# A change to a kernel

A Trainium2 kernel in raw Bass. Each change is traced through the code before it is run; then its result is given, and at the end why.

## The inputs

From the reference program:

~~~python
kernel_name = 'mk_flamingo_gated_d1_seqx_r4_7b7fe6'
~~~

The reference program's inputs, by name, type and shape:

~~~text
x: float32 [2, 1024, 256]
ctx_768: float32 [2, 154, 192]
g_xattn: float32 [1]
g_ffn: float32 [1]
L0_xattn_Wq: float32 [256, 1024]
L0_xattn_Wk: float32 [192, 1024]
L0_xattn_Wv: float32 [192, 1024]
L0_xattn_Wo: float32 [1024, 256]
L0_xattn_bo: float32 [256]
L0_ffn_ln_gamma: float32 [256]
L0_ffn_ln_beta: float32 [256]
L0_ffn_router_w: float32 [8, 256]
L0_ffn_gate_up_w: float32 [8, 1024, 256]
L0_ffn_down_w: float32 [8, 256, 512]
~~~

## The kernel

This version passes the check below. Parts that the changes do not touch are left out, as marked.

~~~python
from contextlib import ExitStack
import concourse.bass as bass
from concourse import mybir
ALU = mybir.AluOpType
ACT = mybir.ActivationFunctionType
F32 = mybir.dt.float32
F32R = mybir.dt.float32r
BF16 = mybir.dt.bfloat16
I32 = mybir.dt.int32
U32 = mybir.dt.uint32
U16 = mybir.dt.uint16
AX_X = mybir.AxisListType.X
P = 128
# ... lines 14 to 19 left out
def pick(buf, t):
    if isinstance(t, int):
        return buf[:, t, :]
    return buf[:, bass.ds(t, 1), :].rearrange("p a d -> p (a d)")
# ... lines 24 to 27 left out
def gated_xattn_moe(nc, x, ctxT, g_x, g_f, Wq, Wk, Wv, Wo, bo, gamma, beta, rwT, guT, dnT, out):
    B, SEQ, D = x.shape
    CD, NKB = ctxT.shape[1], ctxT.shape[2]
    INNER = Wq.shape[1]
    DH = 64
    H = INNER // DH
    E = rwT.shape[1]
    FF2 = guT.shape[2]
    FF = FF2 // 2
    N = B * SEQ
    NT = N // P
    CK = CD // 2
    KD = D // P
    KF = FF // P
    HQ = 4
    UPT = H // HQ
    TPI, GPI = 4, 2
    UPI = UPT * TPI
    NI = NT // TPI
# ... lines 47 to 50 left out
    PW = HQ * NKB
    NBLK = -(-PW // P)
    LASTB = PW - (NBLK - 1) * P
    pieces = [(b, j) for b in range(NBLK) for j in range(HQ) if j * NKB < min((b + 1) * P, PW) and (j + 1) * NKB > b * P]
    blk_cols = [[k for k, pc in enumerate(pieces) if pc[0] == b] for b in range(NBLK)]
    VC = len(pieces) * DH
    REG = N + P
    MT = (2 * N - E) // P + E
    DUMMY = E * REG
    RW = D + 1
# ... lines 61 to 67 stand in the diff
        def sem(name):
            return ctx.enter_context(nc.semaphore(name))
        bank = [ctx.enter_context(nc.psum_tensor(f"bank{n}", [P, 512], F32)) for n in range(8)]
        S_BANK, TA, TB, O_BANK, M_BANK = bank[0:2], bank[2], bank[3], bank[4:6], bank[6:8]
# ... lines 72 to 79 stand in the diff
            s[name] = sem("s_" + name)
        for name, n in dict(stat1=2, stat2=2, xin=2, xq_in=2, xfT_sb=2, ot_hi=2, x_in=4, scores=2, smax=2, exp=2, o_sb=2, ot_ps=2, ot_sb=2, proj=5, proj_hi=5, proj_sb=5).items():
            s[name] = [sem(f"s_{name}{k}") for k in range(n)]
        ident = sb("ident", [P, P])
        gx = sb("gx", [P, 1]); gf = sb("gf", [P, 1])
        tgx = sb("tgx", [P, 1]); tgf = sb("tgf", [P, 1])
        table = sb("table", [P, 2, MT], U16)
        order = sb("order", [P, E], U16)
        with ExitStack() as fctx:
            def fsb(name, shape, dt=F32):
                return fctx.enter_context(nc.sbuf_tensor(name, shape, dt))
# ... lines 91 to 112 left out
        CHUNKS = [(gu_raw, gu_hi, gu_lo, 0), (gu_raw, gu_hi, gu_lo, CHUNK), (dn_raw, dn_hi, dn_lo, 0)]
        def split_high(act, rank, n):
            raw, hi, _, col = CHUNKS[n]
# ... lines 116 to 122 left out
        with ExitStack() as actx:
            def asb(name, shape, dt=F32):
                return actx.enter_context(nc.sbuf_tensor(name, shape, dt))
            wq_hi = asb("wq_hi", [P, KD, INNER], F32R)
            wq_lo = asb("wq_lo", [P, KD, INNER], F32R)
            wo_hi = asb("wo_hi", [P, INNER // P, D], F32R)
            wo_lo = asb("wo_lo", [P, INNER // P, D], F32R)
            k_hi = asb("k_hi", [P, H // 2, B, 2 * NKB], F32R)
            k_lo = asb("k_lo", [P, H // 2, B, 2 * NKB], F32R)
            vdiag = asb("vdiag", [P, B, H // HQ, VC])
# ... lines 133 to 137 left out
            with ExitStack() as early:
                wk = early.enter_context(nc.sbuf_tensor("wk", [CK, 2, INNER], F32))
                wq_raw = early.enter_context(nc.sbuf_tensor("wq_raw", [P, KD, INNER], F32))
# ... lines 141 to 144 left out
            before = asb("before", [P, P], BF16)
            ones = asb("ones", [P, P], BF16)
            neg_half = asb("neg_half", [P, 8])
            eps = asb("eps", [P, 8])
            tie_rank = asb("tie_rank", [P, TPI, E])
            region0 = asb("region0", [P, TPI, E])
            token_no = asb("token_no", [P, NT], I32)
            bo_b = asb("bo_b", [P, D]); gamma_b = asb("gamma_b", [P, D]); beta_b = asb("beta_b", [P, D])
            rw = asb("rw", [P, KD, E])
            x1 = asb("x1", [P, NT, D])
            base_cnt = asb("base_cnt", [P, E])
# ... lines 156 to 163 left out
            with ExitStack() as early:
                ctx_pad = early.enter_context(nc.sbuf_tensor("ctx_pad", [CK, B, 2, P + NKB + P], F32))
                wv = early.enter_context(nc.sbuf_tensor("wv", [CK, 2, INNER], F32))
                wo_raw = early.enter_context(nc.sbuf_tensor("wo_raw", [P, INNER // P, D], F32))
            stat_b = asb("stat_b", [P, 2, TPI, 6]); mv_b = asb("mv_b", [P, 2, TPI, 2])
            vare_b = asb("vare_b", [P, 2, TPI]); rstd_b = asb("rstd_b", [P, 2, TPI])
            xin = asb("xin", [P, TPI, D]); out0 = asb("out0", [P, TPI, D]); xf = asb("xf", [P, TPI, D])
            xfT = asb("xfT", [P, TPI * KD, P])
            lg = asb("lg", [P, TPI, E]); lmax = asb("lmax", [P, TPI]); lsh = asb("lsh", [P, TPI, E]); ex = asb("ex", [P, TPI, E])
# ... lines 173 to 181 stand in the diff
            slot_no = asb("slot_no", [P, MT]); past = asb("past", [P, MT, E]); within = asb("within", [P, MT, E])
            rank_j = asb("rank_j", [P, MT]); row_j = asb("row_j", [P, MT]); none_left = asb("none_left", [P, MT])
            block = actx.enter_context(nc.Block())
            JOB_SLOT = {0: 0, 1: 1, 2: 2, 4: 3, 5: 4}
            JOB_BANK = [0, 1, 0, 0, 1]
            FIRST_BANK = [0, 1, 0, 1, 0]
            TURN, LOGIT, COUNT = 9, 10, 14
            LG0 = 2 * P
            def tile_at(i, n):
                k, r = divmod(n, TPI)
                return (r // 2) * (SEQ // P) + 2 * (i + k) + r % 2
            def two_tiles(i, b):
                first = b * (SEQ // P) + 2 * (i - 1)
                return x1[:, first:first + 2, :] if isinstance(i, int) else x1[:, bass.ds(first, 2), :]
            def four(i):
                first = 2 * (i - 1)
                two = slice(first, first + 2) if isinstance(i, int) else bass.ds(first, 2)
# ... lines 199 to 204 stand in the diff
                    sp.dma_start(ctx_pad[:, b, :, P:P + NKB], ctxT[b].rearrange("(c p) k -> p c k", p=CK)).then_inc(s["ctx_in"], 16)
                sp.dma_start(wk[:, :, :], Wk.rearrange("(c p) n -> p c n", p=CK)).then_inc(s["wk_in"], 16)
# ... lines 207 to 214 stand in the diff
                sp.dma_start(wo_raw[:, :, :], Wo.rearrange("(c p) n -> p c n", p=P)).then_inc(s["wo_in"], 16)
# ... lines 216 to 226 stand in the diff
                sp.wait_ge(s["pos_ps"], NI)
                for rank in range(2):
                    if rank > 0:
                        sp.wait_ge(s["w_in"], 32 * rank)
                    load_weights(sp, rank)
            @block.gpsimd
            def _(pool):
                nc.gpsimd.memset(ctx_pad[:, :, :, 0:P], 0.0)
                nc.gpsimd.memset(ctx_pad[:, :, :, P + NKB:], 0.0).then_inc(s["const"], 1)
# ... lines 236 to 242 left out
                nc.gpsimd.iota(tie_rank[:, :, :], [[0, TPI], [-1, E]], base=E, channel_multiplier=0, allow_small_or_imprecise_dtypes=True)
                nc.gpsimd.iota(region0[:, :, :], [[0, TPI], [REG, E]], base=0, channel_multiplier=0, allow_small_or_imprecise_dtypes=True)
                nc.gpsimd.drain()
                nc.gpsimd.affine_select(out=ident[:, :], in_=ident[:, :], compare_op=ALU.not_equal, fill=1.0,
# ... lines 247 to 253 stand in the diff
                    g = GPI * i + par
                    pool.wait_ge(s["xstat"], g + 1)
# ... lines 256 to 268 stand in the diff
                def add_bias(i, gl):
                    pool.wait_ge(s["xn"], GPI * i + gl + 1)
                    for j in range(2):
# ... lines 272 to 277 left out
                for c in range(4):
                    part = slice(2 * c, 2 * c + 2)
# ... lines 280 to 291 stand in the diff
                    two, shape = slice(2 * b, 2 * b + 2), [P, 2, D]
                    nc.gpsimd.tensor_tensor(xin[:, two, :], two_tiles(i, b), mv_b[:, 0, two, 0:1].to_broadcast(shape), ALU.subtract)
                    nc.gpsimd.drain()
                    nc.gpsimd.tensor_tensor(xin[:, two, :], xin[:, two, :], rstd_b[:, 0, two].unsqueeze(2).to_broadcast(shape), ALU.mult).then_inc(s["xin"][b], 1)
                def second_norm(i, b):
                    route_rstd(i, 1, b)
                    for j in (2 * b, 2 * b + 1):
                        nc.gpsimd.tensor_scalar(xf[:, j, :], xin[:, j, :], mv_b[:, 1, j, 0:1], rstd_b[:, 1, j:j + 1], ALU.subtract, ALU.mult)
                    nc.gpsimd.drain()
                    two, shape = slice(2 * b, 2 * b + 2), [P, 2, D]
# ... lines 302 to 309 stand in the diff
                            if k == 0 and j == 0:
# ... lines 311 to 324 stand in the diff
                    if behind:
                        first_norm(i, 0)
                    if more:
                        rstd_step(i + 1, 0)
                    if behind:
                        first_norm(i, 1)
                        second_norm(i, 0)
                        second_norm(i, 1)
                    if more:
                        add_bias(i + 1, 0)
# ... lines 335 to 358 stand in the diff
                pe.wait_ge(s["wk_in"], 16)
                for m in range(H // 2):
                    if m >= 4:
                        pe.wait_ge(s["k_lo"], m - 3)
# ... lines 363 to 367 left out
                def group_job(g, par, k, banks, free):
                    at = M_BANK[banks[k]]
                    free()
                    if k == 0:
                        pe.wait_ge(s["xn"], g + 1)
                        if isinstance(g, int) and g == 0:
                            pe.wait_ge(s["const"], 2)
                        for j in range(2):
                            for c in range(KD):
                                last = nc.tensor.transpose(at[:, (2 * j + c) * P:(2 * j + c + 1) * P],
                                                           xn[:, par, j, c * P:(c + 1) * P], ident[:, :])
                    else:
                        if k == 1:
                            pe.wait_ge(s["proj_sb"][0], g + 1)
                        for m in range(2):
                            pair = 2 * (k - 1) + m
                            cols = slice(pair * P, (pair + 1) * P)
                            n = 0
                            for c in range(KD):
                                for w, v in ((wq_hi, xT_hi), (wq_lo, xT_hi), (wq_hi, xT_lo)):
                                    last = nc.tensor.matmul(at[:, m * GT:(m + 1) * GT], w[:, c, cols], v[:, c, :],
                                                            start=(n == 0), stop=(n == 5))
                                    n += 1
                    last.then_inc(s["proj"][k], 1)
                def scores(i, u):
                    par, w = (u // 8) % 2, u % 8
                    for hf in range(2):
                        at_least(pe, s["exp"][hf], UPI * i + u)
                        if w < UPT and hf == 0:
                            pe.wait_ge(s["proj_sb"][w + 1], GPI * i + u // 8 + 1)
                        pair = (u % UPT) * 2 + hf
                        tok = ((u // UPT) % 2) * P
                        n = 0
                        for q, k in ((q_hi, k_hi), (q_hi, k_lo), (q_lo, k_hi)):
                            last = nc.tensor.matmul(S_BANK[hf][:, 0:2 * NKB], q[par][:, pair, tok:tok + P], k[:, pair, par, :],
                                                    start=(n == 0), stop=(n == 2))
                            n += 1
                        last.then_inc(s["scores"][hf], 1)
                        yield
                def transpose_probs(i, u):
# ... lines 408 to 411 left out
                    for b in range(NBLK):
                        rows = P if b < NBLK - 1 else LASTB
# ... lines 414 to 418 left out
                def attend(i, u, waits=False):
# ... lines 420 to 429 left out
                    for b in range(NBLK):
                        rows = P if b < NBLK - 1 else LASTB
# ... lines 432 to 438 left out
                def transpose_out(i, u):
                    half = (u % UPT) // 2
# ... lines 441 to 493 left out
                def slot(i, u):
                    first = isinstance(i, int) and i == 0
# ... lines 496 to 501 left out
                    if not first and u == LOGIT + 1:
                        pe.wait_ge(s["lg_read"], i)
                    if not first and u == COUNT + 1:
                        pe.wait_ge(s["pos_read"], i)
# ... lines 506 to 511 left out
                    if w in JOB_SLOT and not (last and u >= 8):
                        k = JOB_SLOT[w]
                        def free():
                            if k == 0:
                                pe.wait_ge(s["proj_sb"][3], g)
                            elif k in (1, 4):
                                at_least(pe, s["y_sb"], TPI * i + u // UPT - 1)
                            else:
                                pe.wait_ge(s["proj_sb"][k - 1 if k == 3 else 0], g + 1)
                        group_job(g, par, k, JOB_BANK, free)
                    if w % UPT == UPT - 1 and not (first and u < UPT):
                        if not (last and u >= 8):
                            pe.wait_ge(s["proj_sb"][1 if w == 3 else 4], g + 1)
                        at_least(pe, s["y_sb"], TPI * i + u // UPT - 1)
                        project_out(i, u)
                    if not (first and u == 0):
# ... lines 528 to 546 stand in the diff
                        for a in range(2):
                            blk, j = pieces[2 * m + a]
                            lo = P + blk * P - j * NKB
                            for c in range(2):
                                last = nc.tensor.matmul(at[:, :].rearrange("p (g a d) -> p g a d", g=H // HQ, a=2)[:, :, a, :],
                                                        ctx_pad[:, b, c, lo:lo + P],
# ... lines 553 to 560 stand in the diff
                    for u in range(UPI):
                        slot(i, u)
                for u in range(UPI):
# ... lines 564 to 568 left out
                project_out(NI, 3)
                turn_features(NI)
                router_logits(NI)
# ... lines 572 to 580 stand in the diff
                        half = slice(a * DH, (a + 1) * DH)
                        last = nc.scalar.activation(k_hi[half, m, :, a * NKB:(a + 1) * NKB],
                                                    bank[m % 4][half, 0:B * NKB].rearrange("p (b k) -> p b k", b=B), ACT.Copy, scale=SCALE)
                    last.then_inc(s["k_hi"], 1)
                def high_part(g, k, banks, par):
                    act.wait_ge(s["proj"][k], g + 1)
                    at = M_BANK[banks[k]]
                    if k == 0:
                        last = nc.scalar.copy(xT_hi[:, :, :].rearrange("p c (j t) -> p j c t", j=2),
                                              at[:, :].rearrange("p (j c t) -> p j c t", j=2, c=KD))
                    else:
                        last = nc.scalar.copy(q_hi[par][:, 2 * k - 2:2 * k, :].rearrange("p m t -> p (m t)"), at[:, :])
                    last.then_inc(s["proj_hi"][k], 1)
# ... lines 594 to 604 left out
                def transposed_out(i, u):
                    half = (u % UPT) // 2
                    act.wait_ge(s["ot_ps"][half], TPI * i + u // UPT)
                    nc.scalar.copy(oT_hi[:, 4 * half:4 * half + 4, :].rearrange("p c t -> p (c t)"), O_BANK[half][:, :]).then_inc(s["ot_hi"][half], 1)
                def turned_features(i):
                    act.wait_ge(s["xfT_ps"], 2 * i - 1)
                    nc.scalar.copy(xfT[:, 0:4, :].rearrange("p c t -> p (c t)"), TA[:, :]).then_inc(s["xfT_sb"][0], 1)
                def router_exp(i):
                    act.wait_ge(s["lsh"], i)
                    nc.scalar.activation(ex[:, :, :], lsh[:, :, :], ACT.Exp).then_inc(s["ex"], 1)
                def slot(i, u):
                    first = isinstance(i, int) and i == 0
# ... lines 617 to 622 left out
                    nc.scalar.copy(pT[u % 2][:, 0:3, :].rearrange("p b t -> p (b t)"), TA[:, 0:3 * P]).then_inc(s["ptA_sb"], 1)
                    next(ahead, None)
                    if u % 2 == 0 and not (first and u < UPT):
                        transposed_out(i, u)
                    w, g = u % 8, GPI * i + u // 8 + 1
                    if w in JOB_SLOT and not (last and u >= 8):
# ... lines 629 to 635 stand in the diff
                        pass
                for u in range(UPI):
                    slot(0, u)
# ... lines 639 to 641 left out
                for u in range(UPI):
                    slot(NI - 1, u)
                transposed_out(NI, 0)
# ... lines 645 to 650 stand in the diff
            def _(dve):
                v = nc.vector
# ... lines 653 to 661 stand in the diff
                    for j in range(2):
                        nc.vector.bn_stats(stat6[:, par, j, :], pick(x1, tile_at(i, 2 * gl + j)))
                    nc.vector.drain()
                    for j in range(2):
                        last = nc.vector.bn_aggr(mv[:, par, j, :], stat6[:, par, j, :])
                    last.then_inc(s["xstat"], 1)
                def normalise(i, gl):
                    par = gl % 2
                    dve.wait_ge(s["xrstd"], GPI * i + gl + 1)
# ... lines 671 to 674 left out
                def low_part(g, k, banks, par):
                    dve.wait_ge(s["proj_hi"][k], g + 1)
                    at = M_BANK[banks[k]]
                    if k == 0:
                        last = nc.vector.tensor_tensor(xT_lo[:, :, :].rearrange("p c (j t) -> p j c t", j=2),
                                                       at[:, :].rearrange("p (j c t) -> p j c t", j=2, c=KD),
                                                       xT_hi[:, :, :].rearrange("p c (j t) -> p j c t", j=2).bitcast(F32), ALU.subtract)
                    else:
                        queries = slice(2 * k - 2, 2 * k)
                        last = nc.vector.tensor_tensor(q_lo[par][:, queries, :].rearrange("p m t -> p (m t)"), at[:, :],
                                                       q_hi[par][:, queries, :].rearrange("p m t -> p (m t)").bitcast(F32), ALU.subtract)
                    last.then_inc(s["proj_sb"][k], 1)
                def maxima(i, u):
                    for hf in range(2):
                        dve.wait_ge(s["scores"][hf], UPI * i + u + 1)
# ... lines 690 to 692 left out
                def scale_out(i, u):
                    half = (u % UPT) // 2
# ... lines 695 to 698 left out
                    nc.vector.tensor_tensor(o_sb[:, half * 512:(half + 1) * 512].rearrange("p (h d) -> p h d", h=8),
                                            O_BANK[half][:, :].rearrange("p (h d) -> p h d", h=8),
                                            rsum[:, :].unsqueeze(2).to_broadcast([P, 8, DH]), ALU.mult).then_inc(s["o_sb"][half], 1)
                def residual_group(i, u):
                    return GPI * i + (u // UPT - 1) // 2
                def transposed_out(i, u):
                    half = (u % UPT) // 2
                    part = slice(4 * half, 4 * half + 4)
                    dve.wait_ge(s["ot_hi"][half], TPI * i + u // UPT)
                    nc.vector.tensor_tensor(oT_lo[:, part, :].rearrange("p c t -> p (c t)"), O_BANK[half][:, :],
                                            oT_hi[:, part, :].rearrange("p c t -> p (c t)").bitcast(F32), ALU.subtract).then_inc(s["ot_sb"][half], 1)
                def add_residual(i, u):
                    dve.wait_ge(s["y"], TPI * i + u // UPT)
                    dve.wait_ge(s["xres"], residual_group(i, u) + 1)
                    tile = pick(x1, tile_at(i, u // UPT - 1))
                    nc.vector.scalar_tensor_tensor(tile, M_BANK[1][:, 0:D], tgx[:, 0:1], tile, ALU.mult, ALU.add).then_inc(s["y_sb"], 1)
                def over_experts(ap):
                    return ap.unsqueeze(2).to_broadcast([P, TPI, E])
                def block_stats(i, j):
                    v.drain()
                    v.bn_stats(stat_b[:, 0, j, :], pick(x1, tile_at(i, j - TPI)))
                    v.drain()
                    last = v.bn_aggr(mv_b[:, 0, j, :], stat_b[:, 0, j, :])
                    if j % 2 == 1:
                        last.then_inc(s["stat1"][j // 2], 1)
                def norm_stats(i, b):
                    dve.wait_ge(s["xin"][b], i)
                    for j in (2 * b, 2 * b + 1):
                        v.bn_stats(stat_b[:, 1, j, :], xin[:, j, :])
                    v.drain()
# ... lines 729 to 734 stand in the diff
                def turned_features(i):
                    dve.wait_ge(s["xfT_ps"], 2 * i)
                    v.tensor_copy(xfT[:, 4:8, :].rearrange("p c t -> p (c t)"), TB[:, :]).then_inc(s["xfT_sb"][1], 1)
                def clamped_logits(i):
                    dve.wait_ge(s["logits"], i)
                    v.tensor_scalar(lg[:, :, :], TB[:, LG0:LG0 + TPI * E].rearrange("p (t e) -> p t e", t=TPI), CLAMP, -CLAMP, ALU.min, ALU.max).then_inc(s["lg_read"], 1)
                def shifted_logits(i):
                    v.drain()
                    then(v.tensor_reduce(lmax[:, :], lg[:, :, :], AX_X, ALU.max))
                    v.tensor_tensor(lsh[:, :, :], lg[:, :, :], over_experts(lmax[:, :]), ALU.subtract).then_inc(s["lsh"], 1)
                def router_probs(i):
                    dve.wait_ge(s["ex"], i)
# ... lines 747 to 761 left out
                        v.tensor_tensor(chosen[:, :, :], pick1[:, 0, :, :], pick1[:, 1, :, :], ALU.add).then_inc(s["chosen"], 1)
                def count_rows(i):
# ... lines 764 to 766 left out
                    v.drain()
                    v.tensor_tensor(base_cnt[:, :], base_cnt[:, :], TB[:, LG0 + TPI * E:LG0 + (TPI + 1) * E], ALU.add).then_inc(s["pos_read"], 1)
                def number_rows(i):
# ... lines 770 to 772 left out
                    v.tensor_copy(row[:, :, :], rowf[:, :, :]).then_inc(s["row_sb"], 1)
# ... lines 774 to 789 left out
                    if u == COUNT + 1:
                        number_rows(i)
# ... lines 792 to 797 stand in the diff
                    next(ahead, None)
                    if not first and u == LOGIT + 1:
# ... lines 800 to 802 left out
                    if u % 2 == 1 and not (first and u < 2):
                        scale_out(i, u - 2)
# ... lines 805 to 817 stand in the diff
                        block_stats(i, u // UPT + 2)
                    if w == 2 and not last:
                        token_stats(i + 1, u // 8)
                    if w == 7 and not last:
# ... lines 822 to 852 stand in the diff
                    dve.wait_ge(s["x_in"][n], 16)
                for u in range(UPI):
                    slot(0, u)
                with dve.Fori(1, NI - 1) as i:
                    for u in range(UPI):
# ... lines 858 to 871 stand in the diff
                shifted_logits(NI)
                router_probs(NI)
                choose(NI, 0)
                choose(NI, 1)
# ... lines 876 to 885 stand in the diff
                then(v.tensor_scalar(tiles[:, :], cnti[:, :], 1, None, ALU.max))
                then(v.scalar_tensor_tensor(key[:, :], tiles[:, :], float(E), expert_no[:, :], ALU.mult, ALU.subtract))
# ... lines 888 to 893 left out
                v.tensor_copy(order[:, :], order_f[:, :]).then_inc(s["order"], 1)
# ... lines 895 to 916 left out
        def _(sp):
# ... lines 918 to 942 left out
        def _(pool):
# ... lines 944 to 973 left out
        def _(pe):
# ... lines 975 to 1043 left out
        def _(act):
# ... lines 1045 to 1089 left out
        def _(dve):
# ... lines 1091 to 1095 left out
            def gated(i, p):
# ... lines 1097 to 1127 left out
def kernel(**inputs):
# ... lines 1129 to 1137 left out
    B, SEQ, D = laid['x'].shape
# ... lines 1139 to 1148 left out
~~~

## The check

Each version is built for the chip and then run in the instruction-level simulator with its race detector on. The run must end, and the outputs must be finite and agree with the reference within bounds. A version can fail by a data race, a semaphore race, a deadlock, NaN or inf, wrong values, a read of memory that it has not written, or a refusal by the build. The simulator fills memory that was never written with NaN and refuses most reads of bytes that still belong to an earlier tile. The race detector takes semaphore waits and drains, with what follows from them, as order. Queue order serves between TensorE's matmuls and transposes, except in the row-tile case below; on another engine it does not order a compute instruction's write after an earlier compute instruction's read, whatever the distance. It also counts as data races, when nothing orders them, two engines on one PSUM bank and 32-partition quadrant, reads included; two matmuls from different row tiles of one tiling mode into one bank and quadrant; and two Pool instructions in which different Q7 cores both read or both write the same 16 partitions, the cores being counted from each operand's start partition. A wait on an engine's compute instruction covers its earlier compute instructions. Most reads of SBUF or PSUM bytes last written under another tensor's name are refused, padding included.

## Change 1, to the kernel above

~~~diff
--- before.py
+++ after.py
@@ -61,7 +61,7 @@
     RT = 2 * N // P // E
     LOOPS = MT // RT
     CHUNK = KF * D
-    FIRST_CHUNKS = [(), (), (0, 1), (2,)]
+    FIRST_CHUNKS = [(), (0,), (1,), (2,)]
     with ExitStack() as ctx:
         def sb(name, shape, dt=F32):
             return ctx.enter_context(nc.sbuf_tensor(name, shape, dt))
@@ -72,8 +72,8 @@
         queue = nc.dram_tensor("expert_queue", [E * REG + P, RW], F32)
         s = {}
         for name in ("const ctx_in wk_in wv_in wq_in wo_in small_in ffn_in tanh wq_hi wq_lo kp k_hi k_lo vp vdone "
-                     "out0 out0_q xf xfT_ps logits lg_read lsh ex chosen pos_ps pos_read row_sb rows_q "
-                     "k_zero zero pads order zero_q wo_split "
+                     "out0 out0_q xf xfT_ps logits lg_read lsh ex chosen pos_ps pos_read row_sb rows_q gated pads_q "
+                     "k_zero zero pads order rs zero_q wo_split "
                      "ptA ptB ptA_sb ptB_sb pv y y_sb "
                      "xstat xrstd xn xres "
                      "w_in w_hi w_lo eT_ps eT_hi eT_lo e_gate e_silu e_up e_hid e_hT_ps e_hT_hi e_hT_lo e_y e_ysb e_tok e_idx e_add").split():
@@ -173,9 +173,9 @@
             esum = asb("esum", [P, TPI]); erec = asb("erec", [P, TPI]); pr = [asb(f"pr{n}", [P, TPI, E]) for n in range(2)]
             gate = asb("gate", [P, 2, TPI]); pick1 = asb("pick1", [P, 2, TPI, E]); top = asb("top", [P, TPI, E]); topm = asb("topm", [P, TPI])
             chosen = asb("chosen", [P, TPI, E], BF16)
-            pos = asb("pos", [P, TPI, E]); posm = asb("posm", [P, 2, TPI, E]); rowf = asb("rowf", [P, 2, TPI]); row = asb("row", [P, 2, TPI], U32)
+            pos = asb("pos", [P, TPI, E]); posm = asb("posm", [P, 2, TPI, E]); rowf = asb("rowf", [P, 2, TPI]); row = asb("row", [P, 2, TPI], U32); row_at = asb("row_at", [P, 2, TPI], U32); no_shift = asb("no_shift", [P, 2], U32)
             rows = asb("rows", [P, 2, TPI, RW])
-            padf = asb("padf", [P, E]); pad = asb("pad", [P, E], U32); lane = asb("lane", [P, 1]); zrow = asb("zrow", [P, RW])
+            padf = asb("padf", [P, E]); pad = asb("pad", [P, E], U16); zrow = asb("zrow", [P, RW])
             cnt1 = asb("cnt1", [P, E]); cnti = asb("cnti", [P, E], I32); tiles = asb("tiles", [P, E]); key = asb("key", [P, E])
             rank_e = asb("rank_e", [P, E]); order_f = asb("order_f", [P, E]); start = asb("start", [P, E]); end = asb("end", [P, E])
             expert_no = asb("expert_no", [P, E]); ahead_of = asb("ahead_of", [P, E, E]); at_rank = asb("at_rank", [P, E, E])
@@ -199,6 +199,7 @@
                 return x1[:, :, :].rearrange("p (b t) d -> p b t d", b=B)[:, :, two, :]
             def halves(buf):
                 return buf.rearrange("p (b t) d -> p b t d", b=B)
+            zero_keys = ((slice(DH, P), slice(0, NKB)), (slice(0, DH), slice(NKB, 2 * NKB)))
             @block.sync
             def _(sp):
                 for b in range(B):
@@ -207,8 +208,8 @@
                 for n in (0, 2, 1, 3):
                     sp.dma_start(x1[:, 4 * n:4 * n + 4, :], x.rearrange("b (t p) d -> p (b t) d", p=P)[:, 4 * n:4 * n + 4, :]).then_inc(s["x_in"][n], 16)
                     if n == 0:
+                        sp.dma_start(wv[:, :, :], Wv.rearrange("(c p) n -> p c n", p=CK)).then_inc(s["wv_in"], 16)
                         sp.dma_start(wq_raw[:, :, :], Wq.rearrange("(c p) n -> p c n", p=P)).then_inc(s["wq_in"], 16)
-                        sp.dma_start(wv[:, :, :], Wv.rearrange("(c p) n -> p c n", p=CK)).then_inc(s["wv_in"], 16)
                 for dst, src in ((gx, g_x), (gf, g_f), (bo_b, bo), (gamma_b, gamma), (beta_b, beta)):
                     sp.dma_start(dst[:, :], src.partition_broadcast(P)).then_inc(s["small_in"], 16)
                 sp.dma_start(rw[:, :, :], rwT.rearrange("(c p) e -> p c e", p=P)).then_inc(s["small_in"], 16)
@@ -216,11 +217,19 @@
                 sp.wait_ge(s["zero"], 1)
                 sp.dma_start(queue[DUMMY:DUMMY + P, :], zrow[:, :]).then_inc(s["zero_q"], 16)
                 sp.dma_start(out[N:N + P, :], zrow[:, 0:D]).then_inc(s["zero_q"], 16)
-                with sp.Fori(0, NI) as i:
+                def send_output(i):
                     sp.wait_ge(s["out0"], i + 1)
                     for b in range(B):
                         dst = out[bass.ds((b * (SEQ // P) + 2 * i) * P, 2 * P), :].rearrange("(t p) d -> p t d", p=P)
                         sp.dma_start(dst, out0[:, 2 * b:2 * b + 2, :]).then_inc(s["out0_q"], 16)
+                with sp.Fori(0, NI - 1) as i:
+                    send_output(i)
+                sp.wait_ge(s["pads"], 1)
+                for e in range(E):
+                    first = sp.value_load(pad[0:1, e:e + 1], min_val=0, max_val=DUMMY - (TPI + 1) * P)
+                    sp.dma_start(queue[bass.ds(first, (TPI + 1) * P), :].rearrange("(a p) d -> p a d", p=P),
+                                 zrow[:, :].unsqueeze(1).to_broadcast([P, TPI + 1, RW])).then_inc(s["pads_q"], 16)
+                send_output(NI - 1)
                 sp.wait_ge(s["out0_q"], 32 * NI)
                 sp.wait_ge(s["zero_q"], 32)
                 sp.wait_ge(s["order"], 1)
@@ -247,7 +256,6 @@
                                         base=0, pattern=[[-1, P]], channel_multiplier=1)
                 nc.gpsimd.affine_select(out=before[:, :], in_=before[:, :], compare_op=ALU.is_gt, fill=0.0,
                                         base=0, pattern=[[1, P]], channel_multiplier=-1).then_inc(s["const"], 1)
-                nc.gpsimd.iota(lane[:, :], [[0, 1]], base=0, channel_multiplier=1, allow_small_or_imprecise_dtypes=True)
                 nc.gpsimd.iota(slot_no[:, :], [[1, MT]], base=0, channel_multiplier=0, allow_small_or_imprecise_dtypes=True)
                 nc.gpsimd.iota(expert_no[:, :], [[1, E]], base=0, channel_multiplier=0, allow_small_or_imprecise_dtypes=True)
                 def rstd_step(i, par):
@@ -256,13 +264,12 @@
                     nc.gpsimd.tensor_tensor(vare[:, par, :], mv[:, par, :, 1], eps[:, 0:2], ALU.add)
                     nc.gpsimd.drain()
                     nc.gpsimd.tensor_tensor(rstd[:, par, :], vare[:, par, :], neg_half[:, 0:2], ALU.pow).then_inc(s["xrstd"], 1)
+                nc.gpsimd.drain()
+                for half, keys in zero_keys:
+                    nc.gpsimd.memset(k_lo[half, :, :, keys].bitcast(F32), 0.0).then_inc(s["k_zero"], 1)
+                    nc.gpsimd.drain()
                 rstd_step(0, 0)
                 rstd_step(0, 1)
-                pool.wait_ge(s["wq_in"], 16)
-                for c in range(KD):
-                    nc.gpsimd.tensor_copy(wq_hi[:, c, :], wq_raw[:, c, :]).then_inc(s["wq_hi"], 1)
-                    pool.wait_ge(s["wq_hi"], c + 1)
-                    nc.gpsimd.tensor_tensor(wq_lo[:, c, :], wq_raw[:, c, :], wq_hi[:, c, :].bitcast(F32), ALU.subtract).then_inc(s["wq_lo"], 1)
                 pool.wait_ge(s["tanh"], 1)
                 nc.gpsimd.tensor_scalar(bo_b[:, :], bo_b[:, :], tgx[:, 0:1], None, ALU.mult)
                 nc.gpsimd.drain()
@@ -280,12 +287,14 @@
                     nc.gpsimd.tensor_copy(wo_hi[:, part, :], wo_raw[:, part, :]).then_inc(s["wo_split"], 1)
                     pool.wait_ge(s["wo_split"], 2 * c + 1)
                     nc.gpsimd.tensor_tensor(wo_lo[:, part, :], wo_raw[:, part, :], wo_hi[:, part, :].bitcast(F32), ALU.subtract).then_inc(s["wo_split"], 1)
-                def route_rstd(i, k, b):
+                def route_rstd(i, k, b, signal=None):
                     two = slice(2 * b, 2 * b + 2)
                     pool.wait_ge(s[("stat1", "stat2")[k]][b], i)
                     nc.gpsimd.tensor_tensor(vare_b[:, k, two], mv_b[:, k, two, 1], eps[:, 0:2], ALU.add)
                     nc.gpsimd.drain()
-                    nc.gpsimd.tensor_tensor(rstd_b[:, k, two], vare_b[:, k, two], neg_half[:, 0:2], ALU.pow)
+                    last = nc.gpsimd.tensor_tensor(rstd_b[:, k, two], vare_b[:, k, two], neg_half[:, 0:2], ALU.pow)
+                    if signal is not None:
+                        last.then_inc(signal, 1)
                     nc.gpsimd.drain()
                 def first_norm(i, b):
                     route_rstd(i, 0, b)
@@ -302,8 +311,14 @@
                     nc.gpsimd.tensor_tensor(xf[:, two, :], xf[:, two, :], gamma_b[:, :].unsqueeze(1).to_broadcast(shape), ALU.mult)
                     nc.gpsimd.drain()
                     nc.gpsimd.tensor_tensor(xf[:, two, :], xf[:, two, :], beta_b[:, :].unsqueeze(1).to_broadcast(shape), ALU.add).then_inc(s["xf"], 1)
-                def queue_rows(i):
-                    pool.wait_ge(s["row_sb"], i)
+                def number_tokens(i):
+                    of_batch = token_no[:, :].rearrange("p (b t) -> p b t", b=B)
+                    first = 2 * (i - 1)
+                    of_batch = of_batch[:, :, first:first + 2] if isinstance(i, int) else of_batch[:, :, bass.ds(first, 2)]
+                    for k in range(2):
+                        nc.gpsimd.tensor_copy(rows[:, k, :, D:RW].bitcast(I32).rearrange("p (b t) o -> p b (t o)", b=B), of_batch)
+                def gated_rows(i):
+                    pool.wait_ge(s["chosen"], i)
                     at_least(pool, s["rows_q"], 16 * 2 * TPI * (i - 1))
                     for k in range(2):
                         for j in range(TPI):
@@ -311,14 +326,15 @@
                                 nc.gpsimd.tensor_tensor(rows[:, 0, 0, 0:D], xf[:, 0, :], gate[:, 0, 0:1].to_broadcast([P, D]), ALU.mult)
                                 continue
                             nc.gpsimd.tensor_scalar(rows[:, k, j, 0:D], xf[:, j, :], gate[:, k, j:j + 1], None, ALU.mult)
-                        of_batch = token_no[:, :].rearrange("p (b t) -> p b t", b=B)
-                        first = 2 * (i - 1)
-                        of_batch = of_batch[:, :, first:first + 2] if isinstance(i, int) else of_batch[:, :, bass.ds(first, 2)]
-                        nc.gpsimd.tensor_copy(rows[:, k, :, D:RW].bitcast(I32).rearrange("p (b t) o -> p b (t o)", b=B), of_batch)
+                    number_tokens(i)
+                    nc.gpsimd.drain()
+                def send_rows(i):
+                    pool.wait_ge(s["row_sb"], i)
+                    nc.gpsimd.tensor_tensor(row_at[:, :, :], row[:, :, :], no_shift[:, :].unsqueeze(2).to_broadcast([P, 2, TPI]), ALU.add)
                     nc.gpsimd.drain()
                     for k in range(2):
                         for j in range(TPI):
-                            nc.gpsimd.indirect_dma_start(queue[:, :], bass.IndirectOffsetOnAxis(row[:, k, j:j + 1], 0),
+                            nc.gpsimd.indirect_dma_start(queue[:, :], bass.IndirectOffsetOnAxis(row_at[:, k, j:j + 1], 0),
                                                          rows[:, k, j, :], None).then_inc(s["rows_q"], 16)
                 def body(i, more=True):
                     behind = not (isinstance(i, int) and i == 0)
@@ -335,24 +351,26 @@
                         rstd_step(i + 1, 1)
                         add_bias(i + 1, 1)
                     if behind:
-                        queue_rows(i)
+                        gated_rows(i)
+                        send_rows(i)
                 body(0)
                 pool.wait_ge(s["vdone"], B * len(pieces) // 2)
                 nc.gpsimd.drain()
                 nc.gpsimd.memset(zrow[:, 0:D], 0.0)
+                nc.gpsimd.memset(no_shift[:, :], 0)
                 nc.gpsimd.iota(zrow[:, D:RW].bitcast(I32), [[0, 1]], base=N, channel_multiplier=1).then_inc(s["zero"], 1)
                 with pool.Fori(1, NI - 1) as i:
                     body(i)
                 body(NI - 1, more=False)
-                for norm in (first_norm, second_norm):
-                    for b in range(B):
-                        norm(NI, b)
-                queue_rows(NI)
-                pool.wait_ge(s["pads"], 1)
-                for e in range(E):
-                    nc.gpsimd.indirect_dma_start(queue[:, :], bass.IndirectOffsetOnAxis(pad[:, e:e + 1], 0),
-                                                 zrow[:, :], None).then_inc(s["rows_q"], 16)
-                pool.wait_ge(s["rows_q"], 16 * (2 * NT + E))
+                for k, b in ((0, 0), (1, 0), (0, 1), (1, 1)):
+                    route_rstd(NI, k, b, s["rs"])
+                pool.wait_ge(s["rows_q"], 16 * 2 * (NT - TPI))
+                number_tokens(NI)
+                nc.gpsimd.drain()
+                pool.wait_ge(s["gated"], 1)
+                pool.wait_ge(s["pads_q"], 16 * E)
+                send_rows(NI)
+                pool.wait_ge(s["rows_q"], 16 * 2 * NT)
             @block.tensor
             def _(pe):
                 pe.wait_ge(s["ctx_in"], 32)
@@ -528,19 +546,9 @@
                         attend(i, u - 1)
                     if not first:
                         route_step(i, u)
-                pe.wait_ge(s["wq_lo"], KD)
-                for k in range(5):
-                    group_job(0, 0, k, FIRST_BANK, lambda: k >= 2 and pe.wait_ge(s["proj_sb"][k - 2], 1))
-                pe.wait_ge(s["k_zero"], 1)
-                pe.wait_ge(s["k_lo"], H // 2)
-                for u in range(2):
-                    for _ in scores(0, u):
-                        pass
-                pe.wait_ge(s["const"], 1)
-                pe.wait_ge(s["wv_in"], 16)
-                n = 0
-                for b in range(B):
+                def values(b):
                     for m in range(len(pieces) // 2):
+                        n = b * (len(pieces) // 2) + m
                         at = bank[2 + n % 4]
                         if n >= 4:
                             pe.wait_ge(s["vdone"], n - 3)
@@ -553,8 +561,21 @@
                                                         wv[:, c, :].rearrange("p (g j d) -> p g j d", j=HQ, d=DH)[:, :, j, :],
                                                         start=(c == 0 and a == 0), stop=(c == 1), skip_group_check=True)
                         last.then_inc(s["vp"], 1)
-                        n += 1
-                pe.wait_ge(s["vdone"], n + 1)
+                first_job = lambda k: group_job(0, 0, k, FIRST_BANK, lambda: k >= 2 and pe.wait_ge(s["proj_sb"][k - 2], 1))
+                first_job(0)
+                pe.wait_ge(s["const"], 1)
+                pe.wait_ge(s["wv_in"], 16)
+                pe.wait_ge(s["k_lo"], H // 2)
+                values(0)
+                pe.wait_ge(s["wq_lo"], KD)
+                for k in range(1, 5):
+                    first_job(k)
+                pe.wait_ge(s["k_zero"], 3)
+                for u in range(2):
+                    for _ in scores(0, u):
+                        pass
+                values(1)
+                pe.wait_ge(s["vdone"], B * len(pieces) // 2 + 1)
                 for u in range(UPI):
                     slot(0, u)
                 with pe.Fori(1, NI - 1) as i:
@@ -572,9 +593,6 @@
                 rows_before(NI)
             @block.scalar
             def _(act):
-                act.wait_ge(s["small_in"], 96)
-                nc.scalar.activation(tgx[:, :], gx[:, :], ACT.Tanh)
-                nc.scalar.activation(tgf[:, :], gf[:, :], ACT.Tanh).then_inc(s["tanh"], 1)
                 for m in range(H // 2):
                     act.wait_ge(s["kp"], m + 1)
                     for a in range(2):
@@ -629,7 +647,14 @@
                         high_part(g, JOB_SLOT[w], JOB_BANK, (u // 8 + 1) % 2)
                     if not first and u == LOGIT + 1:
                         router_exp(i)
-                for k in range(5):
+                high_part(0, 0, FIRST_BANK, 0)
+                act.wait_ge(s["wq_in"], 16)
+                for c in range(KD):
+                    nc.scalar.copy(wq_hi[:, c, :], wq_raw[:, c, :]).then_inc(s["wq_hi"], 1)
+                act.wait_ge(s["small_in"], 96)
+                nc.scalar.activation(tgx[:, :], gx[:, :], ACT.Tanh)
+                nc.scalar.activation(tgf[:, :], gf[:, :], ACT.Tanh).then_inc(s["tanh"], 1)
+                for k in range(1, 5):
                     high_part(0, k, FIRST_BANK, 0)
                 for u in range(2):
                     for _ in exps(0, u):
@@ -645,6 +670,12 @@
                 transposed_out(NI, 2)
                 turned_features(NI)
                 router_exp(NI)
+                act.wait_ge(s["chosen"], NI)
+                act.wait_ge(s["rows_q"], 16 * 2 * (NT - TPI))
+                for k in range(2):
+                    for j in range(TPI):
+                        last = nc.scalar.activation(rows[:, k, j, 0:D], xf[:, j, :], ACT.Copy, scale=gate[:, k, j:j + 1])
+                last.then_inc(s["gated"], 1)
                 for n in range(len(CHUNKS)):
                     split_high(act, 0, n)
             @block.vector
@@ -653,9 +684,8 @@
                 def then(ins):
                     v.drain()
                     return ins
-                for k in (k_hi, k_lo):
-                    nc.vector.memset(k[DH:P, :, :, 0:NKB].bitcast(F32), 0.0)
-                    last = nc.vector.memset(k[0:DH, :, :, NKB:2 * NKB].bitcast(F32), 0.0)
+                for half, keys in zero_keys:
+                    last = nc.vector.memset(k_hi[half, :, :, keys].bitcast(F32), 0.0)
                 last.then_inc(s["k_zero"], 1)
                 def token_stats(i, gl):
                     par = gl % 2
@@ -729,6 +759,21 @@
                     for j in (2 * b, 2 * b + 1):
                         last = v.bn_aggr(mv_b[:, 1, j, :], stat_b[:, 1, j, :])
                     last.then_inc(s["stat2"][b], 1)
+                def first_norm(b):
+                    dve.wait_ge(s["rs"], 2 * b + 1)
+                    for j in (2 * b, 2 * b + 1):
+                        last = v.tensor_scalar(xin[:, j, :], pick(x1, tile_at(NI, j - TPI)), mv_b[:, 0, j, 0:1], rstd_b[:, 0, j:j + 1], ALU.subtract, ALU.mult)
+                    last.then_inc(s["xin"][b], 1)
+                    v.drain()
+                def second_norm(b):
+                    dve.wait_ge(s["rs"], 2 * b + 2)
+                    dve.wait_ge(s["rows_q"], 16 * 2 * (NT - TPI))
+                    for j in (2 * b, 2 * b + 1):
+                        v.scalar_tensor_tensor(xf[:, j, :], xin[:, j, :], mv_b[:, 1, j, 0:1], gamma_b[:, :], ALU.subtract, ALU.mult)
+                    v.drain()
+                    for j in (2 * b, 2 * b + 1):
+                        last = v.scalar_tensor_tensor(xf[:, j, :], xf[:, j, :], rstd_b[:, 1, j:j + 1], beta_b[:, :], ALU.mult, ALU.add)
+                    last.then_inc(s["xf"], 1)
                 def start_output(i):
                     at_least(dve, s["out0_q"], 32 * (i - 1))
                     v.scalar_tensor_tensor(halves(out0[:, :, :]), halves(xin[:, :, :]), tgf[:, 0:1], four(i), ALU.mult, ALU.add).then_inc(s["out0"], 1)
@@ -792,6 +837,7 @@
                 def slot(i, u):
                     first = isinstance(i, int) and i == 0
                     last = isinstance(i, int) and i == NI - 1
+                    w, g = u % 8, GPI * i + u // 8 + 1
                     if not first:
                         route_step_early(i, u)
                     ahead = maxima(i, u + 2) if not (last and u + 2 >= UPI) else iter(())
@@ -805,13 +851,6 @@
                     dve.wait_ge(s["ptB"], UPI * i + u + 1)
                     nc.vector.tensor_copy(pT[u % 2][:, 3:5, :].rearrange("p b t -> p (b t)"), TB[:, 0:2 * P]).then_inc(s["ptB_sb"], 1)
                     next(ahead, None)
-                    if u % 2 == 0 and not (first and u < UPT):
-                        transposed_out(i, u)
-                    w, g = u % 8, GPI * i + u // 8 + 1
-                    if w in JOB_SLOT and not (last and u >= 8):
-                        low_part(g, JOB_SLOT[w], JOB_BANK, (u // 8 + 1) % 2)
-                    if w % UPT == UPT - 1 and not (first and u < UPT):
-                        add_residual(i, u)
                     if u % UPT == 0 and u // UPT > 1:
                         block_stats(i + 1, u // UPT - 2)
                     if not first and u // UPT < 2 and u % UPT == 0:
@@ -822,31 +861,44 @@
                         normalise(i + 1, u // 8)
                     if not first:
                         route_step(i, u)
-                for g in range(2):
-                    dve.wait_ge(s["x_in"][2 * g], 16)
-                    token_stats(0, g)
-                    if g == 1:
+                    if u % 2 == 0 and not (first and u < UPT):
+                        transposed_out(i, u)
+                    if w in JOB_SLOT and not (last and u >= 8):
+                        low_part(g, JOB_SLOT[w], JOB_BANK, (u // 8 + 1) % 2)
+                    if w % UPT == UPT - 1 and not (first and u < UPT):
+                        add_residual(i, u)
+                for m in range(H // 2):
+                    if m == 4:
+                        dve.wait_ge(s["x_in"][0], 16)
+                        token_stats(0, 0)
+                    if m == 7:
                         normalise(0, 0)
-                for m in range(H // 2):
                     dve.wait_ge(s["k_hi"], m + 1)
                     for a in range(2):
                         half, keys = slice(a * DH, (a + 1) * DH), slice(a * NKB, (a + 1) * NKB)
                         last = nc.vector.scalar_tensor_tensor(k_lo[half, m, :, keys], bank[m % 4][half, 0:B * NKB].rearrange("p (b k) -> p b k", b=B),
                                                               SCALE, k_hi[half, m, :, keys].bitcast(F32), ALU.mult, ALU.subtract)
                     last.then_inc(s["k_lo"], 1)
+                def values(b):
+                    for m in range(len(pieces) // 2):
+                        n = b * (len(pieces) // 2) + m
+                        dve.wait_ge(s["vp"], n + 1)
+                        nc.vector.tensor_copy(vdiag[:, b, :, 2 * m * DH:(2 * m + 2) * DH],
+                                              bank[2 + n % 4][:, :].rearrange("p (g c) -> p g c", g=H // HQ)).then_inc(s["vdone"], 1)
+                low_part(0, 0, FIRST_BANK, 0)
+                values(0)
+                for c in range(KD):
+                    dve.wait_ge(s["wq_hi"], c + 1)
+                    nc.vector.tensor_tensor(wq_lo[:, c, :], wq_raw[:, c, :], wq_hi[:, c, :].bitcast(F32), ALU.subtract).then_inc(s["wq_lo"], 1)
+                dve.wait_ge(s["x_in"][2], 16)
+                token_stats(0, 1)
+                for k in range(1, 5):
+                    low_part(0, k, FIRST_BANK, 0)
                 normalise(0, 1)
-                for k in range(5):
-                    low_part(0, k, FIRST_BANK, 0)
                 for u in range(2):
                     for _ in maxima(0, u):
                         pass
-                n = 0
-                for b in range(B):
-                    for m in range(len(pieces) // 2):
-                        dve.wait_ge(s["vp"], n + 1)
-                        nc.vector.tensor_copy(vdiag[:, b, :, 2 * m * DH:(2 * m + 2) * DH],
-                                              bank[2 + n % 4][:, :].rearrange("p (g c) -> p g c", g=H // HQ)).then_inc(s["vdone"], 1)
-                        n += 1
+                values(1)
                 nc.vector.drain()
                 nc.vector.memset(TB[96:P, P:2 * P], 0.0).then_inc(s["vdone"], 1)
                 for n in range(4):
@@ -858,14 +910,21 @@
                         slot(i, u)
                 for u in range(UPI):
                     slot(NI - 1, u)
+                dve.wait_ge(s["zero"], 1)
+                then(v.tensor_tensor(padf[:, :], base_cnt[:, :], region0[:, 0, :], ALU.add))
+                v.tensor_copy(pad[:, :], padf[:, :]).then_inc(s["pads"], 1)
                 scale_out(NI, -1)
+                block_stats(NI, 2)
+                first_norm(0)
                 for u in (0, 2):
                     transposed_out(NI, u)
+                norm_stats(NI, 0)
+                second_norm(0)
                 add_residual(NI, 3)
-                block_stats(NI, 2)
                 block_stats(NI, 3)
-                norm_stats(NI, 0)
+                first_norm(1)
                 norm_stats(NI, 1)
+                second_norm(1)
                 start_output(NI)
                 turned_features(NI)
                 clamped_logits(NI)
@@ -876,10 +935,6 @@
                 count_rows(NI)
                 number_rows(NI)
                 v.drain()
-                dve.wait_ge(s["zero"], 1)
-                then(v.tensor_tensor(padf[:, :], base_cnt[:, :], region0[:, 0, :], ALU.add))
-                then(v.tensor_scalar(padf[:, :], padf[:, :], lane[:, 0:1], None, ALU.add))
-                v.tensor_copy(pad[:, :], padf[:, :]).then_inc(s["pads"], 1)
                 then(v.tensor_scalar(cnt1[:, :], base_cnt[:, :], float(P - 1), None, ALU.add))
                 then(v.tensor_copy(cnti[:, :], cnt1[:, :]))
                 then(v.tensor_scalar(cnti[:, :], cnti[:, :], P.bit_length() - 1, None, ALU.logical_shift_right))
~~~

### Trace

1. Hunks in order.
 - `FIRST_CHUNKS` moves chunk 0 to index 1.
 - Semaphores `gated`, `pads_q` and `rs` are added.
 - `row_at` and `no_shift` are added, `lane` is removed, and `pad` becomes U16.
 - `zero_keys` names the zero blocks of `k_hi`/`k_lo`.
 - SP: the `wv` load moves before `wq_raw`; pads become E direct DMAs of 640 rows; the last output is peeled off.
 - Pool: it zeroes `k_lo` and loses the `wq` split; `queue_rows` becomes `gated_rows`, `number_tokens` and `send_rows`; the tail does only rstd, tokens and sends.
 - PE: job 0, `values(0)`, jobs 1-4, scores, `values(1)`.
 - ACT: tanh moves later; ACT makes `wq_hi` and the last gated rows.
 - DVE: new prologue order, slot order, tail norms, early `pads`.

2. Sizes. `x_in` covers 4 loads of 4 tiles, so NT = 16, N = 2048, NI = 4. A transpose job fills 512 columns with 2*KD blocks, so KD = 2 and D = 256. UPT = 4 follows from slots 0..15, so H = 16. `pT` 0:3 and 3:5 give NBLK = 5, so there are 8 pieces and 4 value jobs per batch.

3. Do 640 pad rows suffice and stay inside a region? `pads` follows slot 15 of NI-1, where PE already waits `pos_read` for NI-1, so `base_cnt` covers 3 blocks, at most 1536. The last block adds at most 512 per expert, and padding to a tile adds at most 127 to an expert that has rows. 512+127 < 640. The highest end is 1536+640 = 2176 = REG, and the maximum for the last expert is exactly `DUMMY - (TPI + 1) * P`. U16 holds this for E up to 30; RT = 2N/P/E points to few experts. Row a*P+p receives `zrow[p]`, so fewer than 128 consecutive pad rows carry distinct token numbers. Values close.

4. Can pads overwrite real rows? In-flight rows of blocks 1..3 lie below `base_cnt`. Block 4 rows go out only after `pool.wait_ge(s["pads_q"], 16 * E)`. The `zero_q` write starts at DUMMY, above. `zrow` is ready because SP waited `zero`. Repeating a DMA source is allowed. Closed.

5. `pad` arithmetic on DVE: `then` drains after the sum, before the copy and before `count_rows(NI)` rewrites `base_cnt`. The sum reads the `base_cnt` of slot 15; `number_rows` and later slot work lie between, but lines 770-772 and the placement of `count_rows` are left out, so a drain there cannot be quoted. The row number is a reduce followed by a copy, which itself needs one.

6. SP circular wait? SP waits `pads` before output NI. DVE's `start_output(NI)` needs `out0_q` 32*(NI-1) = 96, sent by the three loop trips. No cycle.

7. `k_lo` zeroing on Pool. The memset at partition 64 uses other cores than a full-width instruction would on those partitions. A drain stands before the loop and after each memset, so core overlap is closed. `k_zero` totals 2 (Pool) + 1 (DVE) = 3 and PE waits 3, which only all increments meet. DVE's own `k_lo` writes are the complementary keys.

8. Prologue waits. DVE m=4: `token_stats(0,0)` gives `xstat` 1; Pool then gives `xrstd` 1; DVE m=7 gives `xn` 1. PE's last key job needs `k_lo` 4 only. PE job 0 into bank 6 gives `proj[0]`; ACT and DVE read it. PE then waits `k_lo` 8 and writes `values(0)` in banks 2..5, whose key data DVE has finished reading. DVE drains those, then takes `wq_hi`, made by ACT after `wq_in`, and posts `wq_lo` 2. Jobs 1-4 follow, with bank 6 reused after `proj_sb[0]`. `xstat` 2 comes before the low parts and needs no tanh. Scores use banks 0 and 1, covered by `k_lo` 8. `values(1)` has n = 4..7 and waits `vdone` 1..4. PE finally waits 9 = 8 plus the TB memset. No cycle.

9. Early write over an aliased raw buffer? `wk` and `wq_raw` are released, and lines 141 to 144 may allocate over them. `xT_hi` is now written before `wq_raw` is consumed; formerly PE waited `wq_lo` first. Whether `xT_hi` lies there is in left-out lines. `vdiag` is declared before the block, so `values(0)` is safe. `q_hi` is written only after `wq_lo`. The `xT_hi` place stays open but unsupported.

10. Second aliased block: `row_at` and `no_shift` follow `xin`, `out0`, `xf` and `xfT` (16 KiB), thus probably over `wo_raw`. Pool is its reader and drains before the memset of `no_shift`. The first `row_at` write comes in body(1). Closed.

11. DVE slot order. `block_stats(i+1,0)` at u=8 reads the tile finished by `add_residual` at u=7; j=1 at u=12 uses u=11; j=2 at u=0 uses the previous u=15; j=3 at u=4 uses u=3. Each begins with a drain. Can routing now wait on a PE step that needs this slot's low part? Printed logit and row uses sit at LOGIT+1 and COUNT+1, one slot behind PE. At slot 9, PE needs `proj_sb[0]` from slot 8 and `y_sb` from slot 7, so a same-slot turn also closes.

12. Row sending. `gated_rows` waits `chosen`; that increment ends `choose`, so earlier `gate` writes are covered. `row_at` is rewritten only after `rows_q` 128*(i-1). Its u32 + u32 → u32 add is exact on GPSIMD (the Trainium skill, GPSIMD Engine Reference). A drain precedes the DMAs. For blocks 2 and 3, DVE's new `row` and `gate` follow Pool's old reads through `xf`, PE and `logits`; for block 4, through `rows_q` 384.

13. Tail. `rs` 1..4 is k0b0, k1b0, k0b1, k1b1; DVE waits 1, 2, 3, 4 in that order. `stat2[0]` comes from `norm_stats(NI,0)`, before the wait for 2. `xin[b]` reaches 4 and `xf` reaches 8. The old `xin` read by `start_output(NI-1)` is separated by `block_stats`' drain, and Pool's reads by `rs`. `xf` is overwritten after `rows_q` 16*2*12 = 384, hence after Pool's products, while PE's read is covered by `xfT_ps`. `(x-m)*gamma`, a drain, then `*rstd+beta` is the same function. `gamma_b` arrived through `small_in` 96, tanh, Pool and `rs`.

14. ACT's final rows: `chosen` 4 covers `xf` and `gate`; `rows_q` 384 frees `rows`. A per-partition scale is a legal ACTIVATE operand (the Trainium skill, ScalarE: Activation LUTs). Pool writes only column D and waits `gated` before sending. The final total is 512 = 16*2*16.

15. `FIRST_CHUNKS` affects expert-phase splits whose guards are left out; each chunk 0, 1, 2 still appears once.

16. Weighing: the riskiest new accesses are the wide pad DMAs and the tail `xf` writes. They close by `pool.wait_ge(s["pads_q"], 16 * E)` and `dve.wait_ge(s["rows_q"], 16 * 2 * (NT - TPI))`. Open points rest only on unseen lines: the drain before the `pad` sum, the alias of `xT_hi`, and chunk timing. The forecast is a pass.

Verdict before the run: it passes the check (chance of passing: 75 in 100).

### Result

The version passed the check.

## Why change 1 passed

A near version failed with a data race:

~~~text
RaceCondition: Serialization hazard (Pool instruction with Q7 core 4 writing SBUF partitions 64-79 then Pool instruction with Q7 core 0 writing SBUF partitions 64-79): the earlier instruction is Pool instruction #20 and engine Pool is only synchronized with Pool instructions through #16 when the current instruction issues; two Q7 cores both reading, or both writing, the same 16 SBUF partitions at the same time can corrupt data and hang the Pool engine (seen on trn2 hardware). Make the Pool engine wait for the earlier instruction's completion before it issues the current one.
Earlier instruction:
[cut]
~~~

From that version to this one:

~~~diff
--- before.py
+++ after.py
@@ -265,7 +265,8 @@
                     nc.gpsimd.drain()
                     nc.gpsimd.tensor_tensor(rstd[:, par, :], vare[:, par, :], neg_half[:, 0:2], ALU.pow).then_inc(s["xrstd"], 1)
+                nc.gpsimd.drain()
                 for half, keys in zero_keys:
-                    last = nc.gpsimd.memset(k_lo[half, :, :, keys].bitcast(F32), 0.0)
-                last.then_inc(s["k_zero"], 1)
+                    nc.gpsimd.memset(k_lo[half, :, :, keys].bitcast(F32), 0.0).then_inc(s["k_zero"], 1)
+                    nc.gpsimd.drain()
                 rstd_step(0, 0)
                 rstd_step(0, 1)
@@ -570,5 +571,5 @@
                 for k in range(1, 5):
                     first_job(k)
-                pe.wait_ge(s["k_zero"], 2)
+                pe.wait_ge(s["k_zero"], 3)
                 for u in range(2):
                     for _ in scores(0, u):
~~~

The place where this could most easily have broken is the new zeroing of `k_lo` on Pool. `zero_keys` holds one block with partitions `slice(DH, P)` and one with `slice(0, DH)`. Q7 cores are counted from the operand's start partition. A memset that starts at partition 64 therefore has core 0 writing partitions 64-79, where a full-width instruction from partition 0 has core 4 writing them.

The near version had no `nc.gpsimd.drain()` before the loop. Its message names exactly that shape: core 4 writing 64-79, then core 0 writing 64-79, with Pool synchronized only through #16 while the earlier instruction is #20. The earlier one is likely one of the full-width iotas issued just before, such as `slot_no` or `expert_no`; its text is cut.

The drain before the loop makes Pool wait for those instructions. The drain after each memset separates the 64-start memset from the 0-start one, and the last memset from `rstd_step(0, 0)`, whose operands are full width. With neither of these two drains, the first full-width write of `rstd_step(0, 0)` after the 64-start memset would be exposed in the same way (not run alone); the 0-start memset has the same cores on partitions 0-63 as a full-width instruction. The count agrees: two Pool increments and one from DVE meet `pe.wait_ge(s["k_zero"], 3)`. The deciding rule is stated by the message and the check.

On a chip. No chip run of this version is shown, and a pass in the simulator leaves that open.

The trace in hindsight. The forecast was right. Step 7 decided it: it named the partition-64 memset, the core overlap, and the drains before and after, and its 2 + 1 = 3 stands. Step 16 nevertheless ranked "the wide pad DMAs and the tail `xf` writes" as riskiest; the near version's run shows the Pool memsets were at least as fragile, and the two riskiest lines it quoted did not include those drains. Step 3's 2176 and step 14's 512 recount correctly. Steps 5, 9 and 15 rested on left-out lines; step 10 placed `row_at` over `wo_raw` by a guess. The pass settles for the checker the `pad` read, the place of `xT_hi` and the chunk guards.

To carry over. When a Pool instruction starting at a partition other than 0 is added among full-width ones, count the Q7 cores from each operand's start and look for a drain or completion wait on both sides, then recount the semaphore's increments against its wait.
